# Graph convolution and routed expert feed-forward, pipelined over items

A Trainium2 kernel in raw Bass, and a series of changes to it. Each change is traced through the code, then its result is given.

The kernel runs N + 1 steps; step g does the graph convolution of item g, the feed-forward part of item g - 1 (called f) and the preparation of item g + 1. SP issues loads and stores, PE does matmuls and transposes into eight PSUM banks, ACT and DVE move results out of the banks, many of them as high and low f16 halves, and Pool does small elementwise work and the final add into `outb`. Most SBUF buffers hold one item, and the eight banks are shared in turn by many products, so each reuse needs an order. That order comes from counting semaphores: `wait(eng, s, g, per, k)` waits for g * per + k and emits nothing when that is a plain integer of 0 or less.

## The inputs

The reference program's inputs, by name, type and shape:

~~~text
x: float32 [16, 512, 256]
adj: float32 [16, 512, 512]
L0_gnn_W1: float32 [512, 256]
L0_gnn_b1: float32 [512]
L0_gnn_gamma: float32 [512]
L0_gnn_beta: float32 [512]
L0_gnn_W2: float32 [256, 512]
L0_gnn_b2: float32 [256]
L0_ffn_router_w: float32 [256, 4]
L0_ffn_router_b: float32 [4]
L0_ffn_expert_w: float32 [4, 256, 256]
L0_ffn_expert_b: float32 [4, 256]
L0_ffn_out_w: float32 [256, 256]
L0_ffn_out_b: float32 [256]
L0_ffn_norm_w: float32 [256]
~~~

## The kernel

This version passes the check below. Parts that the changes do not touch are left out, as marked.

~~~python
from contextlib import ExitStack
import concourse.bass as bass
from concourse import mybir
ALU = mybir.AluOpType
ACT = mybir.ActivationFunctionType
F32 = mybir.dt.float32
F16 = mybir.dt.float16
BF16 = mybir.dt.bfloat16
I32 = mybir.dt.int32
X = mybir.AxisListType.X
RMAX = bass.bass_isa.ReduceOp.max
P = 128
EPS_LN = 1e-5
EPS_RMS = 1e-6
XS = 2.0 ** 11
A2S = 2.0 ** -9
HS = 2.0 ** 10
WS = 2.0 ** 13
VS = 2.0 ** -19
def build(nc, x, adj, wrow, w1t, b1, gamma, beta, w2t, b2, rw, rb, ew, eb, ow, ob, nw, out):
    N, C, D = x.shape
    DH = w1t.shape[1]
    NE = ew.shape[1]
    CT, KD, KH = C // P, D // P, DH // P
    CG = 2
    assert (C, D, DH, NE) == (512, 256, 512, 4)
    with ExitStack() as ctx:
        def sb(name, shape, dt):
            return ctx.enter_context(nc.sbuf_tensor(name, shape, dt))
        def sem(name):
            return ctx.enter_context(nc.semaphore(name))
        bank = [ctx.enter_context(nc.psum_tensor(f"bank{i}", [P, 512], F32)) for i in range(8)]
        HT_BANK, A1_BANK, D_BANK, A2_BANK = (0, 2, 3, 1), (0, 2), 4, (3, 1)
        A3_BANK, HNT_BANK, V_BANK, U_BANK, B3_BANK = (0, 2, 3, 1), (4, 0, 4, 0), (1, 2), (3, 4), (1, 4)
        XT_BANK, R_BANK, E_BANK, CT_BANK, O_BANK = (5, 6), 7, (5, 6, 7, 5, 6, 7, 5, 6), (7, 5), (6, 7)
# ... lines 36 to 79 left out
        xbn = sb("xbn", [P, CT, 6], F32)
        xmv = sb("xmv", [P, CT, 2], F32)
        xve, xrs, xnm, xnb = (sb(n, [P, CT], F32) for n in ("xve", "xrs", "xnm", "xnb"))
        xn = sb("xn", [P, CT, D], F32)
        xsh, xsl = sb("xsh", [P, CT, D], F16), sb("xsl", [P, CT, D], F16)
# ... lines 85 to 92 left out
        hmv = sb("hmv", [P, CT, 2], F32)
        hve, hrs, hnm, hnb = (sb(n, [P, CT], F32) for n in ("hve", "hrs", "hnm", "hnb"))
        hn = sb("hn", [P, CT, DH], F32)
        hnth, hntl = sb("hnth", [P, CT, KH * P], F16), sb("hntl", [P, CT, KH * P], F16)
        vh, vl = sb("vh", [P, CT, D], F16), sb("vl", [P, CT, D], F16)
        uh, ul = sb("uh", [P, CT, D], F16), sb("ul", [P, CT, D], F16)
        x1 = sb("x1", [P, CT, D], F32)
        ybn = sb("ybn", [P, CT, 6], F32)
        ymv = sb("ymv", [P, CT, 2], F32)
        yve, yrs, ynm, ynb = (sb(n, [P, CT], F32) for n in ("yve", "yrs", "ynm", "ynb"))
        x1k = sb("x1k", [P, CT, D], F32)
        x2 = sb("x2", [P, CT, D], F32)
        x2o = sb("x2o", [P, CT, D], F32)
        xth, xtl = sb("xth", [P, KD, C], F16), sb("xtl", [P, KD, C], F16)
        spare = sb("spare", [P, 1], F32)
        lg = sb("lg", [P, CT, NE], F32)
        ldf, tie, beat = (sb(n, [P, CT, NE, NE], F32) for n in ("ldf", "tie", "beat"))
        rank, lsel, arg, th, wt, mask = (sb(n, [P, CT, NE], F32) for n in ("rank", "lsel", "arg", "th", "wt", "mask"))
        lsum = sb("lsum", [P, CT], F32)
        silu = sb("silu", [P, 4, 512], F32)
        comb = sb("comb", [P, CT, D], F32)
        cth, ctl = sb("cth", [P, KD, C], F16), sb("ctl", [P, KD, C], F16)
        y = sb("y", [P, CT, D], F32)
        ysq = sb("ysq", [P, D], F32)
        yss, yms, yme, yrr = (sb(n, [P, CT], F32) for n in ("yss", "yms", "yme", "yrr"))
        yf = sb("yf", [P, CT, D], F32)
        outb = sb("outb", [P, CT, D], F32)
        w_in, c_pool, c_dve, c_act, c_pe = (sem(n) for n in ("w_in", "c_pool", "c_dve", "c_act", "c_pe"))
        x_in, adj_in, out_st = sem("x_in"), sem("adj_in"), sem("out_st")
        ht_rdy, a3_rdy, hnt_rdy = sem("ht_rdy"), sem("a3_rdy"), sem("hnt_rdy")
        a1_rdy, a2_rdy, v_rdy, u_rdy, b3_rdy = (sem(n) for n in ("a1_rdy", "a2_rdy", "v_rdy", "u_rdy", "b3_rdy"))
        xt_rdy, ct_rdy, o_rdy = sem("xt_rdy"), sem("ct_rdy"), sem("o_rdy")
        d_rdy, lg_rdy = sem("d_rdy"), sem("lg_rdy")
        e_rdy = sem("e_rdy")
        ht_cp, a1_hi, relu_dn, hn_dn, hnt_hi, u_hi, x2_dn, sq_dn, xn_dn = (
            sem(n) for n in ("ht_cp", "a1_hi", "relu_dn", "hn_dn", "hnt_hi", "u_hi", "x2_dn", "sq_dn", "xn_dn"))
        a2_hi, v_hi, xt_hi, ct_hi = (sem(n) for n in ("a2_hi", "v_hi", "xt_hi", "ct_hi"))
        xs_hi, th_dn = sem("xs_hi"), sem("th_dn")
        silu_dn = sem("silu_dn")
        h_made, be_max, be_dn, xs_lo, xstat, lg_dn, arg_dn, mask_dn = (
            sem(n) for n in ("h_made", "be_max", "be_dn", "xs_lo", "xstat", "lg_dn", "arg_dn", "mask_dn"))
        d_step = sem("d_step")
        r_step = sem("r_step")
        a1_lo, z_dn, hbn_dn, hstat, hnt_lo, u_lo, x1_dn, ybn_dn, xbn_dn, yf_dn = (
            sem(n) for n in ("a1_lo", "z_dn", "hbn_dn", "hstat", "hnt_lo", "u_lo", "x1_dn", "ybn_dn", "xbn_dn", "yf_dn"))
        ystat = sem("ystat")
        a2_lo, v_lo, xt_lo, ct_lo, y_dn = (sem(n) for n in ("a2_lo", "v_lo", "xt_lo", "ct_lo", "y_dn"))
        comb_st = sem("comb_st")
        xrs_st, yrs_st = sem("xrs_st"), sem("yrs_st")
        hrs_st = sem("hrs_st")
        rr_st = sem("rr_st")
        xb_st = sem("xb_st")
        w_cur, x1_kept, x2o_dn = sem("w_cur"), sem("x1_kept"), sem("x2o_dn")
        out_rdy = sem("out_rdy")
        def wait(eng, s, g, per, k):
            v = g * per + k
            if not isinstance(v, int) or v > 0:
                eng.wait_ge(s, v)
        def steps(eng, body, prep):
            body(eng, 0, True, False, True)
            with eng.Fori(1, N - 1) as g:
                body(eng, g, True, True, True)
            body(eng, N - 1, True, True, False)
            body(eng, N, False, True, False)
        block = ctx.enter_context(nc.Block())
        NW = 16 * 16
        @block.sync
        def _(sp):
            sp.dma_start(xin[:, :, :], x[0].rearrange("(t p) d -> p t d", p=P)).then_inc(x_in, 16)
            sp.dma_start(adjin[:, :, :], adj[0].rearrange("(t p) e -> p t e", p=P)).then_inc(adj_in, 16)
            for dst, src in (
                (w2f[:, :, :], w2t.rearrange("(k p) f -> p k f", p=P)),
                (gam[:, :], gamma), (bet[:, :], beta),
                (w1f[:, :, :], w1t.rearrange("(k p) h -> p k h", p=P)),
                (ewf[:, :, :].rearrange("p k (e h) -> p k e h", e=NE), ew.rearrange("(k p) e h -> p k e h", p=P)),
                (owf[:, :, :], ow.rearrange("(k p) h -> p k h", p=P)),
                (rwf[:, :, :], rw.rearrange("(k p) e -> p k e", p=P)),
                (ebrow[:, :], eb), (wf[:, :, :], wrow),
                (b1b[:, :], b1.to_broadcast([P, DH])),
                (b2b[:, 0, :], b2.to_broadcast([P, D])), (obb[:, 0, :], ob.to_broadcast([P, D])),
                (nwb[:, :], nw.to_broadcast([P, D])), (rbb[:, 0, :], rb.to_broadcast([P, NE])),
            ):
                sp.dma_start(dst, src).then_inc(w_in, 16)
            def body(sp, g, conv, ffn, prep):
                if prep:
                    wait(sp, h_made, g, 1, 1)
                    sp.dma_start(adjin[:, :, :], adj[g + 1].rearrange("(t p) e -> p t e", p=P)).then_inc(adj_in, 16)
                    wait(sp, xb_st, g, 2, 2)
                    sp.dma_start(xin[:, :, :], x[g + 1].rearrange("(t p) d -> p t d", p=P)).then_inc(x_in, 16)
                if ffn:
                    f = g - 1
                    for j in range(2):
                        wait(sp, out_rdy, f, 2, j + 1)
                        sp.dma_start(out[f].rearrange("(t p) d -> p t d", p=P)[:, CG * j:CG * j + CG, :],
                                     outb[:, CG * j:CG * j + CG, :]).then_inc(out_st, 16)
            steps(sp, body, None)
            sp.wait_ge(out_st, 32 * N)
        NWEIGHTS = 14
        @block.gpsimd
        def _(gp):
            tt = nc.gpsimd.tensor_tensor
            nc.gpsimd.memset(ident[:, :], 0.0).then_inc(c_pool, 1)
            nc.gpsimd.memset(ident16[:, :], 0.0).then_inc(c_pool, 1)
            nc.gpsimd.memset(tri[:, :, :, :], 1.0).then_inc(c_pool, 1)
            for t, v in ((epsln, EPS_LN), (epsrms, EPS_RMS), (mhalf, -0.5), (mone, -1.0), (invd, 1.0 / D)):
                nc.gpsimd.memset(t[:, :], v).then_inc(c_pool, 1)
            gp.wait_ge(c_pool, 8)
            for m in (ident, ident16):
                gp.affine_select(out=m[:, :], in_=m[:, :], compare_op=ALU.not_equal, fill=1.0, base=0,
                                 pattern=[[-1, P]], channel_multiplier=1).then_inc(c_pool, 1)
            gp.affine_select(out=tri[:, :, :, :], in_=tri[:, :, :, :], compare_op=ALU.is_gt, fill=0.0, base=0,
                             pattern=[[0, CT], [1, NE], [-1, NE]], channel_multiplier=0).then_inc(c_pool, 1)
            def root(stat, mv, ve, rs, nm, nb, sem_st, g, per, k, s, stat_per, stat_k):
                wait(gp, stat, g, stat_per, stat_k)
                tt(ve[:, s], mv[:, s, 1], epsln[:, s], ALU.add).then_inc(sem_st, 1)
                tt(nm[:, s], mv[:, s, 0], mone[:, s], ALU.mult).then_inc(sem_st, 1)
                wait(gp, sem_st, g, per, k + 2)
                tt(rs[:, s], ve[:, s], mhalf[:, s], ALU.pow).then_inc(sem_st, 1)
                wait(gp, sem_st, g, per, k + 3)
                tt(nb[:, s], nm[:, s], rs[:, s], ALU.mult).then_inc(sem_st, 1)
            ALL = slice(0, CT)
            def prep_x(g):
                wait(gp, d_rdy, g - 1, 1, 1)
                root(xstat, xmv, xve, xrs, xnm, xnb, xrs_st, g, 4, 0, ALL, 1, 1)
                nc.gpsimd.tensor_copy(wcur[:, :, :], wparts[:, g, :, :]).then_inc(w_cur, 1)
            def make_xb(g):
                wait(gp, xn_dn, g, 4, 4)
                wait(gp, x1_dn, g - 1, 4, 4)
                tt(xb[:, :, :], xin[:, :, :], xn[:, :, :], ALU.add).then_inc(xb_st, 1)
                wait(gp, xb_st, g, 2, 1)
                tt(xb[:, :, :], xb[:, :, :], b2b[:, :, :], ALU.add).then_inc(xb_st, 1)
            gp.wait_ge(c_dve, 1)
            nc.gpsimd.partition_all_reduce(pmax[:, :], mags[:, :], P, RMAX).then_inc(c_pool, 1)
            gp.wait_ge(c_dve, 2)
            prep_x(0)
            make_xb(0)
            def body(gp, g, conv, ffn, prep):
                f = g - 1
                if ffn:
                    wait(gp, x2_dn, f, 4, 4)
                    if not prep:
                        wait(gp, out_rdy, f - 1, 2, 2)
                    tt(x2o[:, :, :], x2[:, :, :], obb[:, :, :], ALU.add).then_inc(x2o_dn, 1)
                    nc.gpsimd.tensor_copy(x1k[:, :, :], x1[:, :, :]).then_inc(x1_kept, 1)
                if prep:
                    prep_x(g + 1)
                if conv:
                    for t in range(CT):
                        root(hstat, hmv, hve, hrs, hnm, hnb, hrs_st, g, 16, 4 * t, slice(t, t + 1), 4, t + 1)
                if ffn:
                    wait(gp, sq_dn, f, 4, 4)
                    tt(yms[:, :], yss[:, :], invd[:, :], ALU.mult).then_inc(rr_st, 1)
                    wait(gp, rr_st, f, 3, 1)
                    tt(yme[:, :], yms[:, :], epsrms[:, :], ALU.add).then_inc(rr_st, 1)
                    wait(gp, rr_st, f, 3, 2)
                    tt(yrr[:, :], yme[:, :], mhalf[:, :], ALU.pow).then_inc(rr_st, 1)
                if conv:
                    root(ystat, ymv, yve, yrs, ynm, ynb, yrs_st, g, 4, 0, ALL, 1, 1)
                if ffn:
                    for j in range(2):
                        s = slice(CG * j, CG * j + CG)
                        wait(gp, yf_dn, f, 4, CG * j + CG)
                        tt(outb[:, s, :], yf[:, s, :], x1k[:, s, :], ALU.add).then_inc(out_rdy, 1)
                if prep:
                    make_xb(g + 1)
                if ffn:
                    wait(gp, out_st, f, 32, 32)
            steps(gp, body, None)
        @block.scalar
        def _(act):
            af = nc.scalar.activation
            def prep_x(g):
                wait(act, xrs_st, g, 4, 4)
                wait(act, xb_st, g - 1, 2, 2)
                wait(act, xs_lo, g - 1, 1, 1)
                for t in range(CT):
                    af(xn[:, t, :], xin[:, t, :], ACT.Identity, bias=xnb[:, t:t + 1],
                       scale=xrs[:, t:t + 1]).then_inc(xn_dn, 1)
                wait(act, xn_dn, g, 4, 4)
                wait(act, a1_rdy, g - 1, 2, 2)
                af(xsh[:, :, :], xn[:, :, :], ACT.Copy, scale=XS).then_inc(xs_hi, 1)
            act.wait_ge(c_pool, 8)
            af(ysq[:, 0:1], epsln[:, 0:1], ACT.Silu).then_inc(c_act, 1)
            prep_x(0)
            act.wait_ge(c_dve, 3)
            for i, (full, hi) in enumerate(((w1f, w1h), (w2g, w2h), (ewf, ewh), (owf, owh), (rwf, rwh))):
                af(hi[:, :, :], full[:, :, :], ACT.Copy, scale=wsc[:, i:i + 1]).then_inc(c_act, 1)
            def hi_rows(dst, src, t, scale, s_hi):
                af(dst, src, ACT.Copy, scale=scale).then_inc(s_hi, 1)
            def expert(act, f, i):
                wait(act, e_rdy, f, 8, i + 1)
                if i >= 4:
                    wait(act, comb_st, f, 16, 4 * ((i - 4) // 2) + 4)
                af(silu[:, i % 4, :], bank[E_BANK[i]][:, :], ACT.Silu, scale=ksc[:, 2:3]).then_inc(silu_dn, 1)
            def relu(act, g, t):
                wait(act, z_dn, g, 4, t + 1)
                af(r[:, t, :], z[:, t, :], ACT.Relu).then_inc(relu_dn, 1)
            def norm_h(act, g, t):
                wait(act, hrs_st, g, 16, 4 * t + 4)
                af(hn[:, t, :], r[:, t, :], ACT.Identity, bias=hnb[:, t:t + 1],
                   scale=hrs[:, t:t + 1]).then_inc(hn_dn, 1)
            def hnt_part(act, g, t):
                wait(act, hnt_rdy, g, 4, t + 1)
                af(hnth[:, t, :], bank[HNT_BANK[t]][:, :], ACT.Copy, scale=HS).then_inc(hnt_hi, 1)
            def v_part(act, g, j):
                wait(act, v_rdy, g, 2, j + 1)
                af(vh[:, CG * j:CG * j + CG, :], bank[V_BANK[j]][:, :].rearrange("p (t d) -> p t d", t=CG),
                   ACT.Copy, scale=VS).then_inc(v_hi, 1)
            def ct_part(act, f, j):
                wait(act, ct_rdy, f, 2, j + 1)
                af(cth[:, :, 256 * j:256 * j + 256], bank[CT_BANK[j]][:, :].rearrange("p (k c) -> p k c", k=KD),
                   ACT.Copy).then_inc(ct_hi, 1)
            def squares(act, f, j):
                wait(act, y_dn, f, 2, j + 1)
                for t in range(CG * j, CG * j + CG):
                    wait(act, sq_dn, f, 4, t)
                    af(ysq[:, :], y[:, t, :], ACT.Square, accum_out=yss[:, t:t + 1]).then_inc(sq_dn, 1)
            def body(act, g, conv, ffn, prep):
                f = g - 1
                if conv:
                    wait(act, be_max, g - 1, 1, 1)
                    for k in range(CT):
                        wait(act, ht_rdy, g, 4, k + 1)
                        af(ht16[:, k, :], bank[HT_BANK[k]][:, 0:256].bitcast(F16), ACT.Copy,
                           accum_out=deg[:, k:k + 1]).then_inc(ht_cp, 1)
                if ffn:
                    wait(act, yrs_st, f, 4, 4)
                    for t in range(CT):
                        af(x2[:, t, :], x1[:, t, :], ACT.Identity, bias=ynb[:, t:t + 1],
                           scale=yrs[:, t:t + 1]).then_inc(x2_dn, 1)
                if conv:
                    wait(act, be_dn, g, 1, 1)
                    for e in range(CT):
                        if e % CG == 0:
                            wait(act, a1_rdy, g, 2, e // CG + 1)
                        af(a1h[:, e, :], bank[A1_BANK[e // CG]][:, 256 * (e % CG):256 * (e % CG) + 256], ACT.Copy,
                           scale=be[:, e:e + 1]).then_inc(a1_hi, 1)
                if ffn:
                    for j in range(2):
                        wait(act, xt_rdy, f, 2, j + 1)
                        af(xth[:, :, 256 * j:256 * j + 256],
                           bank[XT_BANK[j]][:, :].rearrange("p (k c) -> p k c", k=KD),
# ... lines 335 to 339 left out
                if ffn:
# ... lines 341 to 343 left out
                    expert(act, f, 1)
                if prep:
                    prep_x(g + 1)
                if conv:
# ... lines 348 to 377 left out
                if conv:
                    for e in range(CT):
                        if e % CG == 0:
                            wait(act, u_rdy, g, 2, e // CG + 1)
                        af(uh[:, e, :], bank[U_BANK[e // CG]][:, 256 * (e % CG):256 * (e % CG) + 256], ACT.Copy,
                           scale=be[:, e:e + 1]).then_inc(u_hi, 1)
                if ffn:
                    squares(act, f, 1)
            steps(act, body, None)
        @block.vector
        def _(dve):
            v = nc.vector
            TT, TS, STT = v.tensor_tensor, v.tensor_scalar, v.scalar_tensor_tensor
            own = sem("dve_setup")
            count = [0]
            def done(ins):
                count[0] += 1
                ins.then_inc(own, 1)
                dve.wait_ge(own, count[0])
            def prep_h(g):
                wait(dve, adj_in, g, 16, 16)
                wait(dve, u_rdy, g - 1, 2, 2)
                TS(h16[:, :, :], adjin[:, :, :], 0.0, None, ALU.not_equal).then_inc(h_made, 1)
            def prep_x_stats(g):
                wait(dve, x_in, g, 16, 16)
                for t in range(CT):
                    v.bn_stats(xbn[:, t, :], xin[:, t, :]).then_inc(xbn_dn, 1)
            def prep_x_aggr(g):
                wait(dve, xbn_dn, g, 4, 4)
                wait(dve, xrs_st, g - 1, 4, 4)
                v.memset(spare[:, :], 0.0)
                for t in range(CT):
                    ins = v.bn_aggr(xmv[:, t, :], xbn[:, t, :])
                ins.then_inc(xstat, 1)
            def prep_x_lo(g):
                wait(dve, xs_hi, g, 1, 1)
                STT(xsl[:, :, :], xn[:, :, :], XS, xsh[:, :, :], ALU.mult, ALU.subtract).then_inc(xs_lo, 1)
            prep_h(0)
            prep_x_stats(0)
            prep_x_aggr(0)
            done(v.memset(mags[:, :], 0.0))
            done(v.memset(ones[:, :], 1.0))
            done(v.memset(ebias[:, :], 0.0))
            done(v.memset(vbias[:, :], 0.0))
            dve.wait_ge(w_in, 16 * NWEIGHTS)
# ... lines 423 to 427 left out
            def magnitude(col, src, rows, n, scale):
                done(STT(absbuf[0:rows, 0:n], src, -1.0, src, ALU.mult, ALU.max))
                done(v.reduce_max(mags[0:rows, col:col + 1], absbuf[0:rows, 0:n], X))
                if scale != 1.0:
                    done(TS(mags[0:rows, col:col + 1], mags[0:rows, col:col + 1], scale, None, ALU.mult))
# ... lines 433 to 477 left out
            def combine(f, t):
                for e in range(NE):
                    src = silu[:, (2 * t + e // 2) % 4, D * (e % 2):D * (e % 2) + D]
                    m = mask[:, t, e:e + 1]
                    if e % 2 == 0:
                        wait(dve, silu_dn, f, 8, 2 * t + e // 2 + 1)
                    if e == 0:
                        TS(comb[:, t, :], src, m, None, ALU.mult).then_inc(comb_st, 1)
                    else:
                        wait(dve, comb_st, f, 16, 4 * t + e)
                        STT(comb[:, t, :], src, m, comb[:, t, :], ALU.mult, ALU.add).then_inc(comb_st, 1)
            def z_part(g, t):
                wait(dve, a3_rdy, g, 4, t + 1)
                STT(z[:, t, :], bank[A3_BANK[t]][:, :], dna[:, t:t + 1], b1b[:, :], ALU.mult, ALU.add).then_inc(z_dn, 1)
            def h_stats(g, t):
                wait(dve, relu_dn, g, 4, t + 1)
                v.bn_stats(hbn[:, t, :], r[:, t, :]).then_inc(hbn_dn, 1)
            def h_aggr(g, t):
                v.bn_aggr(hmv[:, t, :], hbn[:, t, :]).then_inc(hstat, 1)
            def hnt_part(g, t):
                wait(dve, hnt_hi, g, 4, t + 1)
                STT(hntl[:, t, :], bank[HNT_BANK[t]][:, :], HS, hnth[:, t, :], ALU.mult, ALU.subtract).then_inc(hnt_lo, 1)
            def v_part(g, j):
                wait(dve, v_hi, g, 2, j + 1)
                s = slice(CG * j, CG * j + CG)
                STT(vl[:, s, :], bank[V_BANK[j]][:, :].rearrange("p (t d) -> p t d", t=CG), VS, vh[:, s, :],
                    ALU.mult, ALU.subtract).then_inc(v_lo, 1)
            def ct_part(f, j):
                wait(dve, ct_hi, f, 2, j + 1)
                s = slice(256 * j, 256 * j + 256)
                TT(ctl[:, :, s], bank[CT_BANK[j]][:, :].rearrange("p (k c) -> p k c", k=KD), cth[:, :, s],
                   ALU.subtract).then_inc(ct_lo, 1)
            def y_part(f, j):
                wait(dve, o_rdy, f, 2, j + 1)
                if j == 0:
                    wait(dve, x2o_dn, f, 1, 1)
                s = slice(CG * j, CG * j + CG)
                STT(y[:, s, :], bank[O_BANK[j]][:, :].rearrange("p (t d) -> p t d", t=CG), ksc[:, 3:4], x2o[:, s, :],
                    ALU.mult, ALU.add).then_inc(y_dn, 1)
            def body(dve, g, conv, ffn, prep):
                f = g - 1
                if conv:
                    wait(dve, ht_cp, g, 4, 4)
                    TS(dmax[:, :], deg[:, :], 1.0, None, ALU.max).then_inc(be_max, 1)
                    wait(dve, be_max, g, 1, 1)
                    v.reciprocal(be[:, :], dmax[:, :]).then_inc(be_dn, 1)
                    for e in range(CT):
                        if e % CG == 0:
                            wait(dve, a1_hi, g, 4, e + CG)
                        STT(a1l[:, e, :], bank[A1_BANK[e // CG]][:, 256 * (e % CG):256 * (e % CG) + 256],
                            be[:, e:e + 1], a1h[:, e, :], ALU.mult, ALU.subtract).then_inc(a1_lo, 1)
                    wait(dve, d_rdy, g, 1, 1)
                    v.reduce_sum(dsum[:, :], bank[D_BANK][:, 0:CT * 4].rearrange("p (t w) -> p t w", w=4)[:, :, 0:3],
                                 X).then_inc(d_step, 1)
                    wait(dve, d_step, g, 6, 1)
                    TS(dclip[:, :], dsum[:, :], 1.2e-38, None, ALU.max).then_inc(d_step, 1)
                    wait(dve, d_step, g, 6, 2)
                    v.reciprocal(drec[:, :], dclip[:, :]).then_inc(d_step, 1)
                    wait(dve, d_step, g, 6, 3)
                    STT(dn[:, :], dsum[:, :], 0.0, drec[:, :], ALU.is_gt, ALU.mult).then_inc(d_step, 1)
                    wait(dve, d_step, g, 6, 4)
                    TS(dna[:, :], dn[:, :], ksc[:, 0:1], None, ALU.mult).then_inc(d_step, 1)
                    TS(dnb[:, :], dn[:, :], ksc[:, 1:2], None, ALU.mult).then_inc(d_step, 1)
# ... lines 541 to 546 left out
                if conv:
                    for k in range(KD):
                        wait(dve, a2_hi, g, 2, k + 1)
                        STT(a2l[:, k, :], bank[A2_BANK[k]][:, :], A2S, a2h[:, k, :], ALU.mult,
                            ALU.subtract).then_inc(a2_lo, 1)
                if prep:
                    prep_x_stats(g + 1)
                if ffn:
# ... lines 555 to 557 left out
                    wait(dve, lg_dn, f, 1, 1)
                    TT(ldf[:, :, :, :], lg[:, :, :].unsqueeze(2).to_broadcast([P, CT, NE, NE]),
                       lg[:, :, :].unsqueeze(3).to_broadcast([P, CT, NE, NE]), ALU.subtract).then_inc(r_step, 1)
                if prep:
                    prep_x_aggr(g + 1)
                if ffn:
                    flat = (lambda t: t[:, :, :, :].rearrange("p t e j -> p (t e j)"))
                    wait(dve, r_step, f, 8, 1)
                    STT(flat(tie), flat(ldf), 0.0, flat(tri), ALU.is_ge, ALU.mult).then_inc(r_step, 1)
                    wait(dve, r_step, f, 8, 2)
                    STT(flat(beat), flat(ldf), 0.0, flat(tie), ALU.is_gt, ALU.max).then_inc(r_step, 1)
                    wait(dve, r_step, f, 8, 3)
                    v.reduce_sum(rank[:, :, :], beat[:, :, :, :], X).then_inc(r_step, 1)
# ... lines 571 to 582 left out
                    combine(f, 0)
                if prep:
                    prep_x_lo(g + 1)
                if conv:
# ... lines 587 to 589 left out
                    z_part(g, 1)
                    h_stats(g, 0)
                    z_part(g, 2)
                    h_stats(g, 1)
                    wait(dve, hbn_dn, g, 4, 1)
                    z_part(g, 3)
                    h_aggr(g, 0)
                    wait(dve, hbn_dn, g, 4, 2)
                    h_stats(g, 2)
                    h_aggr(g, 1)
                    wait(dve, hbn_dn, g, 4, 3)
                    h_stats(g, 3)
                    h_aggr(g, 2)
                    wait(dve, hbn_dn, g, 4, 4)
                    v.memset(spare[:, :], 0.0)
                if ffn:
                    combine(f, 1)
                if conv:
                    h_aggr(g, 3)
                if ffn:
                    combine(f, 2)
                    combine(f, 3)
                if conv:
                    hnt_part(g, 0)
                    hnt_part(g, 1)
                    hnt_part(g, 2)
                    v_part(g, 0)
                    hnt_part(g, 3)
                if ffn:
                    ct_part(f, 0)
                if conv:
                    v_part(g, 1)
                if ffn:
                    ct_part(f, 1)
                    y_part(f, 0)
                if conv:
                    for e in range(CT):
                        if e % CG == 0:
                            wait(dve, u_hi, g, 4, e + CG)
                        STT(ul[:, e, :], bank[U_BANK[e // CG]][:, 256 * (e % CG):256 * (e % CG) + 256],
                            be[:, e:e + 1], uh[:, e, :], ALU.mult, ALU.subtract).then_inc(u_lo, 1)
                if ffn:
                    y_part(f, 1)
                if prep:
                    prep_h(g + 1)
                if conv:
                    wait(dve, xb_st, g, 2, 2)
                    if ffn:
                        wait(dve, x1_kept, f, 1, 1)
                    for j in range(2):
                        wait(dve, b3_rdy, g, 2, j + 1)
                        for t in range(CG * j, CG * j + CG):
                            STT(x1[:, t, :], bank[B3_BANK[j]][:, 256 * (t % CG):256 * (t % CG) + 256],
                                dnb[:, t:t + 1], xb[:, t, :], ALU.mult, ALU.add).then_inc(x1_dn, 1)
                        for t in range(CG * j, CG * j + CG):
                            wait(dve, x1_dn, g, 4, t + 1)
                            v.bn_stats(ybn[:, t, :], x1[:, t, :]).then_inc(ybn_dn, 1)
                if ffn:
                    wait(dve, rr_st, f, 3, 3)
                    for t in range(CT):
                        if t == 1 and conv:
                            wait(dve, ybn_dn, g, 4, 4)
                        STT(yf[:, t, :], y[:, t, :], yrr[:, t:t + 1], nwb[:, :], ALU.mult, ALU.mult).then_inc(yf_dn, 1)
                        if t == 1 and conv:
                            for a in range(CT):
                                ins = v.bn_aggr(ymv[:, a, :], ybn[:, a, :])
                            ins.then_inc(ystat, 1)
                elif conv:
                    wait(dve, ybn_dn, g, 4, 4)
                    v.memset(spare[:, :], 0.0)
                    for a in range(CT):
                        ins = v.bn_aggr(ymv[:, a, :], ybn[:, a, :])
                    ins.then_inc(ystat, 1)
            steps(dve, body, None)
        @block.tensor
        def _(pe):
            mm = nc.tensor.matmul
            def three(outp, lh, ll, rh, rl, first, last):
                mm(outp, lh, rh, start=first, stop=False)
                mm(outp, lh, rl, start=False, stop=False)
                return mm(outp, ll, rh, start=False, stop=last)
            pe.wait_ge(w_in, 16 * NWEIGHTS)
            for k in range(KH):
                ins = mm(bank[0][0:1, 0:D], bet[:, k:k + 1], w2f[:, k, :], start=(k == 0), stop=(k == KH - 1))
            ins.then_inc(c_pe, 1)
            def experts(f, t):
                for p in range(2):
                    i = 2 * t + p
                    b = bank[E_BANK[i]][:, :]
                    if i == 2:
                        wait(pe, lg_dn, f, 1, 1)
                    if i >= 3:
                        wait(pe, silu_dn, f, 8, i - 2)
                    mm(b, ones[:, :], ebias[:, 512 * p:512 * p + 512], start=True, stop=False)
                    for k in range(KD):
# ... lines 685 to 687 left out
            def transposed_h(g, t):
                wait(pe, hn_dn, g, 4, t + 1)
                if t >= 2:
                    wait(pe, hnt_lo, g, 4, t - 1)
                for k in range(KH):
                    ins = nc.tensor.transpose(bank[HNT_BANK[t]][:, P * k:P * k + P], hn[:, t, P * k:P * k + P], ident[:, :])
                ins.then_inc(hnt_rdy, 1)
            def v_tile(g, t):
                wait(pe, hnt_lo, g, 4, t + 1)
                if t == 0:
                    wait(pe, z_dn, g, 4, 4)
                b = bank[V_BANK[t // CG]][:, D * (t % CG):D * (t % CG) + D]
                mm(b, ones[:, :], vbias[:, :], start=True, stop=False)
                for k in range(KH):
                    ins = three(b, hnth[:, t, P * k:P * k + P], hntl[:, t, P * k:P * k + P], w2h[:, k, :], w2l[:, k, :],
                                False, k == KH - 1)
                if t % CG == CG - 1:
                    ins.then_inc(v_rdy, 1)
            def transposed_comb(f, j):
                if j == 0:
                    wait(pe, silu_dn, f, 8, 6)
                wait(pe, comb_st, f, 16, 4 * (CG * j + CG))
                for k in range(KD):
                    for t in range(CG):
                        ins = nc.tensor.transpose(bank[CT_BANK[j]][:, 256 * k + P * t:256 * k + P * t + P],
                                                  comb[:, CG * j + t, P * k:P * k + P], ident[:, :])
                ins.then_inc(ct_rdy, 1)
            def out_product(f, j):
                wait(pe, ct_lo, f, 2, j + 1)
                for t in range(CG * j, CG * j + CG):
                    b = bank[O_BANK[j]][:, D * (t % CG):D * (t % CG) + D]
                    for k in range(KD):
                        ins = three(b, cth[:, k, P * t:P * t + P], ctl[:, k, P * t:P * t + P], owh[:, k, :], owl[:, k, :],
                                    k == 0, k == KD - 1)
                ins.then_inc(o_rdy, 1)
            def incidence(g, banks, weights, hi, lo, s_rdy):
                for e in range(CT):
                    b = bank[banks[e // CG]][:, D * (e % CG):D * (e % CG) + D]
                    for k in range(CT):
                        mm(b, weights[:, k, P * e:P * e + P], hi[:, k, :], start=(k == 0), stop=False)
                        ins = mm(b, weights[:, k, P * e:P * e + P], lo[:, k, :], start=False, stop=(k == CT - 1))
                    if e % CG == CG - 1:
                        ins.then_inc(s_rdy, 1)
            def body(pe, g, conv, ffn, prep):
                f = g - 1
                if conv:
                    wait(pe, h_made, g, 1, 1)
                    for k in range(CT):
                        s, per, n = ((hnt_lo, 4, 4), (v_lo, 2, 2), (u_lo, 4, 2), (x1_dn, 4, 2))[k]
                        wait(pe, s, g - 1, per, n)
                        for c in range(CT):
                            ins = nc.tensor.transpose(bank[HT_BANK[k]][:, 0:256].bitcast(F16)[:, P * c:P * c + P],
                                                      h16[:, c, P * k:P * k + P], ident16[:, :])
                        ins.then_inc(ht_rdy, 1)
                    wait(pe, xs_lo, g, 1, 1)
                    wait(pe, ht_cp, g, 4, 2)
                    incidence(g, A1_BANK, h16, xsh, xsl, a1_rdy)
                    wait(pe, ht_cp, g, 4, 4)
                    wait(pe, w_cur, g, 1, 1)
                    wait(pe, x1_dn, g - 1, 4, 4)
                    for t in range(CT):
                        for k in range(CT):
                            ins = mm(bank[D_BANK][:, 4 * t:4 * t + 3], ht16[:, k, P * t:P * t + P], wcur[:, k, :],
                                     start=(k == 0), stop=(k == CT - 1))
                    ins.then_inc(d_rdy, 1)
                if ffn:
                    for j in range(2):
                        wait(pe, x2_dn, f, 4, CG * j + CG)
                        for k in range(KD):
                            for t in range(CG):
                                ins = nc.tensor.transpose(bank[XT_BANK[j]][:, 256 * k + P * t:256 * k + P * t + P],
                                                          x2[:, CG * j + t, P * k:P * k + P], ident[:, :])
                        ins.then_inc(xt_rdy, 1)
                if conv:
                    wait(pe, a1_lo, g, 4, 4)
                    for d in range(KD):
                        for k in range(CT):
                            mm(bank[A2_BANK[d]][:, :], a1h[:, k, P * d:P * d + P], ht16[:, k, :], start=(k == 0), stop=False)
                            ins = mm(bank[A2_BANK[d]][:, :], a1l[:, k, P * d:P * d + P], ht16[:, k, :], start=False,
                                     stop=(k == CT - 1))
                        ins.then_inc(a2_rdy, 1)
                if ffn:
                    wait(pe, xt_lo, f, 2, 2)
                    for t in range(CT):
                        for k in range(KD):
# ... lines 773 to 776 left out
                if conv:
                    wait(pe, a2_lo, g, 2, 2)
                    for t in range(CT):
                        for k in range(KD):
# ... lines 781 to 801 left out
                if conv:
                    wait(pe, v_lo, g, 2, 2)
                    incidence(g, U_BANK, h16, vh, vl, u_rdy)
                if ffn:
                    out_product(f, 1)
                if conv:
                    wait(pe, u_lo, g, 4, 4)
                    incidence(g, B3_BANK, ht16, uh, ul, b3_rdy)
            pe.wait_ge(c_pool, 11)
            pe.wait_ge(c_dve, 4)
            steps(pe, body, None)
def kernel(x, adj, L0_gnn_W1, L0_gnn_b1, L0_gnn_gamma, L0_gnn_beta, L0_gnn_W2, L0_gnn_b2, L0_ffn_router_w,
           L0_ffn_router_b, L0_ffn_expert_w, L0_ffn_expert_b, L0_ffn_out_w, L0_ffn_out_b, L0_ffn_norm_w):
# ... lines 815 to 817 left out
    def arr(a):
        return np.ascontiguousarray(a)
# ... lines 820 to 842 left out
    args = [nc.dram_tensor(k, a.shape, mybir.dt.from_np(a.dtype), kind="ExternalInput").ap() for k, a in arrays.items()]
    res = nc.dram_tensor("out", (n, c, d), F32, kind="ExternalOutput").ap()
# ... lines 845 to 848 left out
~~~

## The check

Each version is built for the chip and then run in the instruction-level simulator with its race detector on. The run must end, and the outputs must be finite and agree with the reference within bounds. A version can fail by a data race (a PSUM bank conflict among them), a semaphore race, a deadlock, NaN or inf, wrong values, a read of memory that it has not written, or a refusal by the build. The simulator fills memory that was never written with NaN and refuses most reads of bytes that still belong to an earlier tile.

## Change 1, to the kernel above

~~~diff
--- before.py
+++ after.py
@@ -230,8 +230,8 @@
                 f = g - 1
                 if ffn:
                     wait(gp, x2_dn, f, 4, 4)
-                    if not prep:
-                        wait(gp, out_rdy, f - 1, 2, 2)
+                    wait(gp, y_dn, f - 1, 2, 2)
+                    wait(gp, out_rdy, f - 1, 2, 2)
                     tt(x2o[:, :, :], x2[:, :, :], obb[:, :, :], ALU.add).then_inc(x2o_dn, 1)
                     nc.gpsimd.tensor_copy(x1k[:, :, :], x1[:, :, :]).then_inc(x1_kept, 1)
                 if prep:
@@ -252,6 +252,8 @@
                     for j in range(2):
                         s = slice(CG * j, CG * j + CG)
                         wait(gp, yf_dn, f, 4, CG * j + CG)
+                        if j == 0:
+                            wait(gp, out_st, f - 1, 32, 32)
                         tt(outb[:, s, :], yf[:, s, :], x1k[:, s, :], ALU.add).then_inc(out_rdy, 1)
                 if prep:
                     make_xb(g + 1)
@@ -281,7 +283,9 @@
                 af(dst, src, ACT.Copy, scale=scale).then_inc(s_hi, 1)
             def expert(act, f, i):
                 wait(act, e_rdy, f, 8, i + 1)
-                if i >= 4:
+                if i < 4:
+                    wait(act, comb_st, f - 1, 16, 16)
+                else:
                     wait(act, comb_st, f, 16, 4 * ((i - 4) // 2) + 4)
                 af(silu[:, i % 4, :], bank[E_BANK[i]][:, :], ACT.Silu, scale=ksc[:, 2:3]).then_inc(silu_dn, 1)
             def relu(act, g, t):
@@ -304,6 +308,8 @@
                    ACT.Copy).then_inc(ct_hi, 1)
             def squares(act, f, j):
                 wait(act, y_dn, f, 2, j + 1)
+                if j == 0:
+                    wait(act, rr_st, f - 1, 3, 3)
                 for t in range(CG * j, CG * j + CG):
                     wait(act, sq_dn, f, 4, t)
                     af(ysq[:, :], y[:, t, :], ACT.Square, accum_out=yss[:, t:t + 1]).then_inc(sq_dn, 1)
@@ -317,6 +323,7 @@
                            accum_out=deg[:, k:k + 1]).then_inc(ht_cp, 1)
                 if ffn:
                     wait(act, yrs_st, f, 4, 4)
+                    wait(act, x2o_dn, f - 1, 1, 1)
                     for t in range(CT):
                         af(x2[:, t, :], x1[:, t, :], ACT.Identity, bias=ynb[:, t:t + 1],
                            scale=yrs[:, t:t + 1]).then_inc(x2_dn, 1)
@@ -753,6 +760,8 @@
                 if ffn:
                     for j in range(2):
                         wait(pe, x2_dn, f, 4, CG * j + CG)
+                        if j == 1:
+                            wait(pe, y_dn, f - 1, 2, 2)
                         for k in range(KD):
                             for t in range(CG):
                                 ins = nc.tensor.transpose(bank[XT_BANK[j]][:, 256 * k + P * t:256 * k + P * t + P],
~~~

The change adds a `y_dn` wait before the `x2o` add, makes the `out_rdy` wait there independent of `prep`, and adds previous-item waits before writes to `outb`, `silu`, `yss`, `x2` and `XT_BANK[1]`. Two things are to be checked: whether every added wait names a count its producer reaches without waiting on the waiter, and whether each `f - 1` wait is already satisfied when `f` is 0.

On Pool the added waits ask for `y_dn` and `out_rdy` at 2f and `out_st` at 32f. Pool's previous step already ended on `wait(gp, out_st, f, 32, 32)`, which for that item is the same 32f, and those stores waited for `out_rdy` up to 2f, behind `yf` and `y_dn`. On ACT, `comb_st` at 16f needs `silu_dn` up to 8f, `rr_st` at 3f needs `sq_dn` up to 4f, and `x2o_dn` at f needs `x2_dn` up to 4f: all ACT's own work for item f - 1, one step earlier. PE's `y_dn` at 2f needs `o_rdy` at 2f, from `out_product` in PE's earlier step. No producer waits on the waiter's current step.

`wait` computes `v = g * per + k`, and every added call has k equal to per. With f equal to 0 the call passes -1, so v is 0. Inside `Fori` the wait is emitted with that value, and a count that starts at 0 meets it, so the first item is not held.

Verdict: it passes the check.

Result: the version passed the check.

## Change 2, on top of change 1

~~~diff
--- before.py
+++ after.py
@@ -231,7 +231,6 @@
                 if ffn:
                     wait(gp, x2_dn, f, 4, 4)
                     wait(gp, y_dn, f - 1, 2, 2)
-                    wait(gp, out_rdy, f - 1, 2, 2)
                     tt(x2o[:, :, :], x2[:, :, :], obb[:, :, :], ALU.add).then_inc(x2o_dn, 1)
                     nc.gpsimd.tensor_copy(x1k[:, :, :], x1[:, :, :]).then_inc(x1_kept, 1)
                 if prep:
@@ -257,8 +256,6 @@
                         tt(outb[:, s, :], yf[:, s, :], x1k[:, s, :], ALU.add).then_inc(out_rdy, 1)
                 if prep:
                     make_xb(g + 1)
-                if ffn:
-                    wait(gp, out_st, f, 32, 32)
             steps(gp, body, None)
         @block.scalar
         def _(act):
@@ -711,8 +708,6 @@
                 if t % CG == CG - 1:
                     ins.then_inc(v_rdy, 1)
             def transposed_comb(f, j):
-                if j == 0:
-                    wait(pe, silu_dn, f, 8, 6)
                 wait(pe, comb_st, f, 16, 4 * (CG * j + CG))
                 for k in range(KD):
                     for t in range(CG):
~~~

The change removes the Pool waits on `out_rdy` and on `out_st` at the end of a step, and the `silu_dn` wait in `transposed_comb`. Two things are to be checked: whether `transposed_comb(f, 0)` writes bank 7 only after `expert(act, f, 5)` has read it, also in the step without `conv`, and whether the copy into `x1k` follows the previous `outb` add's read of it.

`CT_BANK[0]` and `E_BANK[5]` are both 7. `transposed_comb(f, 0)` now asks only for `comb_st` at 16f + 8; `combine(f, 1)` gets there from `silu_dn` 8f + 4, and `experts` asks for 8f + 5 at i = 7. The read in `expert(act, f, 5)` counts as 8f + 6. In the step without `conv` the write is one count short, a fault that sits behind that step's experts and combines.

The `x1k` copy is met first, at the head of step N. Step N - 1 has `prep` False, so Pool skips `make_xb` and ends on the two `outb` adds, which read `x1k`. Step N waits for `x2_dn` at 4N, which follows the `yrs_st` root issued before those adds, and for `y_dn` at 2N - 2, which precedes `yf`. Neither covers the adds, so the copy's write races the j = 0 add's read. By the Trainium skill's GPSIMD Engine Reference each core finishes its own partitions in turn, so a chip would not be harmed; the race detector demands a wait.

Verdict: it fails with a data race.

Result: the version failed with a data race.

~~~text
RaceCondition: Single-core race (core 0)
WRITE(x1k) without proper synchronization with prior op READ(x1k) which is Pool instruction #555, but this WRITE is only synchronized with Pool instructions through #554.
Prior Instruction I-400 :  PL TensorTensor wait:S[out_st]>=448 out=[dt.float32@outb_set:[[1024, 128], [1, 512]]] in=[dt.float32@yf_set:[[1024, 128], [1, 512]], dt.float32@x1k_set:[[1024, 128], [1, 512]]] op=AluOpType.add  update:S[out_rdy]++1
Current Instruction I-406 :  PL TensorCopy out=[dt.float32@x1k_set:[[1024, 128], [1, 1024]]] in=[dt.float32@x1_set:[[1024, 128], [1, 1024]]]  update:S[x1_kept]++1
~~~

## Change 3, on top of change 1

~~~diff
--- before.py
+++ after.py
@@ -257,8 +257,6 @@
                         tt(outb[:, s, :], yf[:, s, :], x1k[:, s, :], ALU.add).then_inc(out_rdy, 1)
                 if prep:
                     make_xb(g + 1)
-                if ffn:
-                    wait(gp, out_st, f, 32, 32)
             steps(gp, body, None)
         @block.scalar
         def _(act):
@@ -412,7 +410,6 @@
             def prep_x_aggr(g):
                 wait(dve, xbn_dn, g, 4, 4)
                 wait(dve, xrs_st, g - 1, 4, 4)
-                v.memset(spare[:, :], 0.0)
                 for t in range(CT):
                     ins = v.bn_aggr(xmv[:, t, :], xbn[:, t, :])
                 ins.then_inc(xstat, 1)
~~~

The change removes the Pool wait on `out_st` at the end of each step and the `spare` memset ahead of the `bn_aggr` loop in `prep_x_aggr`. Two things are to be checked: whether the remaining waits order every reuse of `outb`, `x1k` and `silu` in the next step, and whether `bn_aggr` reads `xbn` only after all four `bn_stats` writes have completed.

Pool's j = 0 add into `outb` stands behind `wait(gp, out_st, f - 1, 32, 32)`, a count of 32f: two stores of 16 for each of the f earlier items. The j = 1 add is issued after that same wait. The `x1k` copy stands behind `out_rdy` at 2f, reached when both adds of item f - 1, which read `x1k`, have completed. `expert` writes slots 0 to 3 after `comb_st` 16f, the end of all four `combine` calls of item f - 1; i = 4 and 5 wait for 16f + 4, and i = 6 and 7 for 16f + 8. Each reuse has a wait of its own, so the wait at the step's end added nothing.

`prep_x_stats` issues four `bn_stats`, each adding one to `xbn_dn` on completion. `prep_x_aggr` opens with `wait(dve, xbn_dn, g, 4, 4)`, that is 4g + 4, and 4 for the first item. `xrs_st` at 4g shows that Pool has read the old `xmv`. The memset wrote only `spare`; the count alone holds `bn_aggr` behind all four writes.

Verdict: it passes the check.

Result: the version passed the check.

## Change 4, to the kernel above

~~~diff
--- before.py
+++ after.py
@@ -255,8 +255,6 @@
                         tt(outb[:, s, :], yf[:, s, :], x1k[:, s, :], ALU.add).then_inc(out_rdy, 1)
                 if prep:
                     make_xb(g + 1)
-                if ffn:
-                    wait(gp, out_st, f, 32, 32)
             steps(gp, body, None)
         @block.scalar
         def _(act):
~~~

The change removes the Pool engine's wait on `out_st` at the end of each step that has `ffn`. Two things are to be checked: whether each add into `outb` starts only after the previous item's store has read those rows, and whether the reuse of `silu`, `x2o` and `x1k` in the next step is ordered by waits other than the removed one.

SP's store reads `outb` and adds 16 to `out_st`; Pool's add for the next item writes the same bytes. That add waits for `yf_dn` at 4f + 2, a DVE count fed by `rr_st`, `sq_dn` and `y_dn` of item f. `out_rdy` counts adds, before a store starts. While `prep` is True, the load of `x[g + 1]` queues behind the stores of item f - 1, and DVE waits for it in `prep_x_stats` ahead of `yf`; by the Trainium skill's DMA: Bandwidth & Descriptors, a later completion on one engine's queue means the earlier read is over. Step N - 1 has `prep` False and issues no load. Its j = 0 add overwrites `outb` with the j = 0 store of item N - 3 unordered.

The other buffers hold. `squares(act, f, 1)` ends ACT's step behind `y_dn`, so the next `silu` and `x2` writes, and the `x2o` add behind `x2_dn`, follow the old reads. For `x1k`, `make_xb` waits on `xb_st` after the adds, and `out_rdy` at 2f serves steps without `prep`. The race on `outb` stands.

Verdict: it fails with a data race.

Result: the version failed with a data race.

~~~text
RaceCondition: Single-core race (core 0)
WRITE(outb) without proper synchronization with prior op READ(outb) that updates out_st to 432, but this WRITE only waited on out_st >= 416. The prior op is SDMA packets on HWDGE queue of SP (qSPDynamicHW) engines 0,1,2,3,4,5,6,7,8,9,10,11,12,13,14,15 (#72 on engine 0).
Prior Instruction I-106 :  SP DMACopy out=[dt.float32@out_set:R[SP_tmp_104][[256, 128], [32768, 2], [1, 256]], R64[SP_bcreg1_lo:SP_bcreg1_hi]] in=[dt.float32@outb_set:[[1024, 128], [256, 2], [1, 256]], R64[SP_bcreg1_lo:SP_bcreg1_hi]] queue=qSPDynamicHW mode=Copy oob_is_err=True cce_op=AluOpType.bypass single_packet=False ant_dge_precooked=True  update:S[out_st]+=16
[cut]
~~~

## Change 5, to the kernel above

~~~diff
--- before.py
+++ after.py
@@ -601,7 +601,6 @@
                     h_stats(g, 3)
                     h_aggr(g, 2)
                     wait(dve, hbn_dn, g, 4, 4)
-                    v.memset(spare[:, :], 0.0)
                 if ffn:
                     combine(f, 1)
                 if conv:
~~~

The change removes the memset of `spare` that follows the last `hbn_dn` wait in the vector engine's body. Two things are to be checked: whether `h_aggr(g, 3)` reads `hbn` only after `h_stats(g, 3)` has completed in the first step, where no `combine` stands between, and whether that order also holds in the steps where `combine(f, 1)` follows the wait.

In step 0 DVE issues `h_stats(g, 3)`, `h_aggr(g, 2)` and then `wait(dve, hbn_dn, g, 4, 4)`. Each `h_stats` adds one to `hbn_dn` when its `bn_stats` completes, so with g = 0 the count is 4 only after all four have written `hbn`. With `ffn` False, `h_aggr(g, 3)` is next in the stream and reads `hbn[:, 3, :]`, the slot covered by the fourth increment. The semaphore holds the read back, and the memset, which wrote only `spare`, had no part in it.

In a step with `ffn` the count is 4g + 4 and `combine(f, 1)` follows the wait. Its instructions read `silu` and `mask` and update `comb`, not `hbn`. DVE's queue is strict FIFO, so `h_aggr(g, 3)`, issued after the combine, is also behind the wait; the combine's `silu_dn` and `comb_st` waits can only delay it further. `spare` keeps 0.0 from the memset in `prep_x_aggr(0)`, so its contents are the same without this write. The order holds in every step.

Verdict: it passes the check.

Result: the version passed the check.

## Change 6, on top of change 1

~~~diff
--- before.py
+++ after.py
@@ -283,9 +283,7 @@
                 af(dst, src, ACT.Copy, scale=scale).then_inc(s_hi, 1)
             def expert(act, f, i):
                 wait(act, e_rdy, f, 8, i + 1)
-                if i < 4:
-                    wait(act, comb_st, f - 1, 16, 16)
-                else:
+                if i >= 4:
                     wait(act, comb_st, f, 16, 4 * ((i - 4) // 2) + 4)
                 af(silu[:, i % 4, :], bank[E_BANK[i]][:, :], ACT.Silu, scale=ksc[:, 2:3]).then_inc(silu_dn, 1)
             def relu(act, g, t):
@@ -323,7 +321,6 @@
                            accum_out=deg[:, k:k + 1]).then_inc(ht_cp, 1)
                 if ffn:
                     wait(act, yrs_st, f, 4, 4)
-                    wait(act, x2o_dn, f - 1, 1, 1)
                     for t in range(CT):
                         af(x2[:, t, :], x1[:, t, :], ACT.Identity, bias=ynb[:, t:t + 1],
                            scale=yrs[:, t:t + 1]).then_inc(x2_dn, 1)
@@ -760,8 +757,6 @@
                 if ffn:
                     for j in range(2):
                         wait(pe, x2_dn, f, 4, CG * j + CG)
-                        if j == 1:
-                            wait(pe, y_dn, f - 1, 2, 2)
                         for k in range(KD):
                             for t in range(CG):
                                 ins = nc.tensor.transpose(bank[XT_BANK[j]][:, 256 * k + P * t:256 * k + P * t + P],
~~~

The change removes three previous-item waits: `comb_st` in `expert`, `x2o_dn` before the writes of `x2`, and `y_dn` before the transposes into `XT_BANK[1]`. Two things are to be checked: whether `expert` overwrites `silu` slots 0 to 3 only after the previous item's `combine` reads, and whether the transposes into bank 6 start only after `y_part` has read it for the previous item.

`combine(f, 2)` and `combine(f, 3)` are the last readers of slots 0 to 3. ACT ends each step that has `ffn` with `squares(act, f, 1)`, which for item f - 1 waits for `y_dn` at 2f. That count needs `o_rdy` at 2f, so `out_product(f, 1)` of that item has passed `ct_lo`, behind `ct_hi` and `ct_rdy`; and `transposed_comb` with j = 1 had waited for `comb_st` at 16(f - 1) + 16 = 16f. All sixteen combine instructions are complete before ACT enters the next step, so the next `expert` writes follow them.

`XT_BANK[1]` and `O_BANK[0]` are both 6, and `y_part` with j = 0 reads that bank. The transposes with j = 1 wait for `x2_dn` at 4f + 4. ACT writes those `x2` tiles after the same `squares` wait on `y_dn` 2f, so bank 6 has been read. The removed `x2o_dn` wait guarded `x2` itself: Pool's add reads it, and `y_part` with j = 0 waits for `x2o_dn` of its item before adding to `y_dn`. ACT's wait on 2f therefore covers that read too.

Verdict: it passes the check.

Result: the version passed the check.

## Change 7, on top of change 3

~~~diff
--- before.py
+++ after.py
@@ -104,7 +104,6 @@
         x2 = sb("x2", [P, CT, D], F32)
         x2o = sb("x2o", [P, CT, D], F32)
         xth, xtl = sb("xth", [P, KD, C], F16), sb("xtl", [P, KD, C], F16)
-        spare = sb("spare", [P, 1], F32)
         lg = sb("lg", [P, CT, NE], F32)
         ldf, tie, beat = (sb(n, [P, CT, NE, NE], F32) for n in ("ldf", "tie", "beat"))
         rank, lsel, arg, th, wt, mask = (sb(n, [P, CT, NE], F32) for n in ("rank", "lsel", "arg", "th", "wt", "mask"))
@@ -212,8 +211,8 @@
                 tt(nb[:, s], nm[:, s], rs[:, s], ALU.mult).then_inc(sem_st, 1)
             ALL = slice(0, CT)
             def prep_x(g):
+                root(xstat, xmv, xve, xrs, xnm, xnb, xrs_st, g, 4, 0, ALL, 1, 1)
                 wait(gp, d_rdy, g - 1, 1, 1)
-                root(xstat, xmv, xve, xrs, xnm, xnb, xrs_st, g, 4, 0, ALL, 1, 1)
                 nc.gpsimd.tensor_copy(wcur[:, :, :], wparts[:, g, :, :]).then_inc(w_cur, 1)
             def make_xb(g):
                 wait(gp, xn_dn, g, 4, 4)
@@ -229,11 +228,11 @@
             def body(gp, g, conv, ffn, prep):
                 f = g - 1
                 if ffn:
+                    wait(gp, ystat, f, 1, 1)
+                    nc.gpsimd.tensor_copy(x1k[:, :, :], x1[:, :, :]).then_inc(x1_kept, 1)
                     wait(gp, x2_dn, f, 4, 4)
                     wait(gp, y_dn, f - 1, 2, 2)
-                    wait(gp, out_rdy, f - 1, 2, 2)
                     tt(x2o[:, :, :], x2[:, :, :], obb[:, :, :], ALU.add).then_inc(x2o_dn, 1)
-                    nc.gpsimd.tensor_copy(x1k[:, :, :], x1[:, :, :]).then_inc(x1_kept, 1)
                 if prep:
                     prep_x(g + 1)
                 if conv:
@@ -282,7 +281,7 @@
             def expert(act, f, i):
                 wait(act, e_rdy, f, 8, i + 1)
                 if i < 4:
-                    wait(act, comb_st, f - 1, 16, 16)
+                    wait(act, comb_st, f - 1, 16, 4 * ((i + 4) // 2) + 4)
                 else:
                     wait(act, comb_st, f, 16, 4 * ((i - 4) // 2) + 4)
                 af(silu[:, i % 4, :], bank[E_BANK[i]][:, :], ACT.Silu, scale=ksc[:, 2:3]).then_inc(silu_dn, 1)
@@ -307,7 +306,7 @@
             def squares(act, f, j):
                 wait(act, y_dn, f, 2, j + 1)
                 if j == 0:
-                    wait(act, rr_st, f - 1, 3, 3)
+                    wait(act, rr_st, f - 1, 3, 1)
                 for t in range(CG * j, CG * j + CG):
                     wait(act, sq_dn, f, 4, t)
                     af(ysq[:, :], y[:, t, :], ACT.Square, accum_out=yss[:, t:t + 1]).then_inc(sq_dn, 1)
@@ -526,8 +525,7 @@
                     wait(dve, be_max, g, 1, 1)
                     v.reciprocal(be[:, :], dmax[:, :]).then_inc(be_dn, 1)
                     for e in range(CT):
-                        if e % CG == 0:
-                            wait(dve, a1_hi, g, 4, e + CG)
+                        wait(dve, a1_hi, g, 4, e + 1)
                         STT(a1l[:, e, :], bank[A1_BANK[e // CG]][:, 256 * (e % CG):256 * (e % CG) + 256],
                             be[:, e:e + 1], a1h[:, e, :], ALU.mult, ALU.subtract).then_inc(a1_lo, 1)
                     wait(dve, d_rdy, g, 1, 1)
@@ -605,7 +603,6 @@
                     h_stats(g, 3)
                     h_aggr(g, 2)
                     wait(dve, hbn_dn, g, 4, 4)
-                    v.memset(spare[:, :], 0.0)
                 if ffn:
                     combine(f, 1)
                 if conv:
@@ -628,8 +625,7 @@
                     y_part(f, 0)
                 if conv:
                     for e in range(CT):
-                        if e % CG == 0:
-                            wait(dve, u_hi, g, 4, e + CG)
+                        wait(dve, u_hi, g, 4, e + 1)
                         STT(ul[:, e, :], bank[U_BANK[e // CG]][:, 256 * (e % CG):256 * (e % CG) + 256],
                             be[:, e:e + 1], uh[:, e, :], ALU.mult, ALU.subtract).then_inc(u_lo, 1)
                 if ffn:
@@ -660,7 +656,7 @@
                             ins.then_inc(ystat, 1)
                 elif conv:
                     wait(dve, ybn_dn, g, 4, 4)
-                    v.memset(spare[:, :], 0.0)
+                    v.memset(ldf[:, 0, 0, 0:1], 0.0)
                     for a in range(CT):
                         ins = v.bn_aggr(ymv[:, a, :], ybn[:, a, :])
                     ins.then_inc(ystat, 1)
@@ -708,8 +704,6 @@
                 if t % CG == CG - 1:
                     ins.then_inc(v_rdy, 1)
             def transposed_comb(f, j):
-                if j == 0:
-                    wait(pe, silu_dn, f, 8, 6)
                 wait(pe, comb_st, f, 16, 4 * (CG * j + CG))
                 for k in range(KD):
                     for t in range(CG):
@@ -757,8 +751,7 @@
                 if ffn:
                     for j in range(2):
                         wait(pe, x2_dn, f, 4, CG * j + CG)
-                        if j == 1:
-                            wait(pe, y_dn, f - 1, 2, 2)
+                        wait(pe, y_dn, f - 1, 2, j + 1)
                         for k in range(KD):
                             for t in range(CG):
                                 ins = nc.tensor.transpose(bank[XT_BANK[j]][:, 256 * k + P * t:256 * k + P * t + P],
~~~

The change drops `spare`, moves the `x1k` copy behind `ystat`, loosens several waits to finer counts, and removes the `out_rdy` wait and the `silu_dn` wait in `transposed_comb`. Two things are to be checked: whether `transposed_comb(f, 0)` writes bank 7 only after `expert(act, f, 5)` has read it, and whether the `x1k` copy follows the previous `outb` add's read.

`transposed_comb(f, 0)` writes bank 7 after `comb_st` 16f + 8, which rests on `silu_dn` 8f + 4; `experts` asks for 8f + 5 at i = 7, while the read in `expert(act, f, 5)` counts as 8f + 6. In the step without `conv` this is one short. The `x1k` copy in step N waits for `ystat` at N, a count Pool's `root` had already passed before the previous `outb` adds, so their read is uncovered. Both faults need `ffn`, which step 0 lacks.

Step 0 breaks earlier. `A1_BANK` is (0, 2), so e = 0 and e = 1 share bank 0, in columns 0 to 255 and 256 to 511, on all 128 partitions. ACT waits for `a1_rdy` at e = 0 and goes straight on to e = 1, adding one to `a1_hi` each time. DVE now waits for e + 1, so at count 1 its `a1l` read of bank 0 runs beside ACT's read for e = 1. The hardware does not arbitrate two engines on one bank and quadrant. The per-tile `u_hi` wait repeats this on bank 3, later in the step.

Verdict: it fails with a data race.

Result: the version failed with a data race.

~~~text
PsumBankConflict: PSUM bank conflict (core 0): DVE READ(bank0) and the earlier Activation READ(bank0) both use PSUM bank 0, partitions 0-31, and nothing orders them: the earlier instruction is Activation instruction #17 and engine DVE is only synchronized with Activation instructions through #16. Two engines may not access one 2048-byte PSUM bank within the same 32-partition quadrant at the same time, reads included and whether or not their bytes overlap (here partitions 0-127 on Activation and 0-127 on DVE): the bank is one single-ported RAM per partition and the hardware does not arbitrate. On trn2 the NEFF runs to completion and NRT reports TRAINIUM_NC_ERROR_TYPE_PSUM_COLLISION (NRT_EXEC_COMPLETED_WITH_ERR, code 1004), a colliding read can return corrupted data and a colliding Activation or DVE write is mostly dropped; measured for every pairing of a PE write, an Activation read or write and a DVE read or write in one block, clean across quadrants and across banks. Order the two with a semaphore wait, or put them on different banks. (neuron-cc's scheduler fences such pairs, in a pass concourse does not run; Tile serializes the accesses to each PSUM bank.)
[cut]
~~~

## Change 8, to the kernel above

~~~diff
--- before.py
+++ after.py
@@ -230,8 +230,7 @@
                 f = g - 1
                 if ffn:
                     wait(gp, x2_dn, f, 4, 4)
-                    if not prep:
-                        wait(gp, out_rdy, f - 1, 2, 2)
+                    wait(gp, y_dn, f - 1, 2, 2)
                     tt(x2o[:, :, :], x2[:, :, :], obb[:, :, :], ALU.add).then_inc(x2o_dn, 1)
                     nc.gpsimd.tensor_copy(x1k[:, :, :], x1[:, :, :]).then_inc(x1_kept, 1)
                 if prep:
@@ -304,6 +303,8 @@
                    ACT.Copy).then_inc(ct_hi, 1)
             def squares(act, f, j):
                 wait(act, y_dn, f, 2, j + 1)
+                if j == 0:
+                    wait(act, rr_st, f - 1, 3, 3)
                 for t in range(CG * j, CG * j + CG):
                     wait(act, sq_dn, f, 4, t)
                     af(ysq[:, :], y[:, t, :], ACT.Square, accum_out=yss[:, t:t + 1]).then_inc(sq_dn, 1)
@@ -317,6 +318,7 @@
                            accum_out=deg[:, k:k + 1]).then_inc(ht_cp, 1)
                 if ffn:
                     wait(act, yrs_st, f, 4, 4)
+                    wait(act, x2o_dn, f - 1, 1, 1)
                     for t in range(CT):
                         af(x2[:, t, :], x1[:, t, :], ACT.Identity, bias=ynb[:, t:t + 1],
                            scale=yrs[:, t:t + 1]).then_inc(x2_dn, 1)
@@ -704,8 +706,6 @@
                 if t % CG == CG - 1:
                     ins.then_inc(v_rdy, 1)
             def transposed_comb(f, j):
-                if j == 0:
-                    wait(pe, silu_dn, f, 8, 6)
                 wait(pe, comb_st, f, 16, 4 * (CG * j + CG))
                 for k in range(KD):
                     for t in range(CG):
@@ -753,6 +753,8 @@
                 if ffn:
                     for j in range(2):
                         wait(pe, x2_dn, f, 4, CG * j + CG)
+                        if j == 1:
+                            wait(pe, y_dn, f - 1, 2, 2)
                         for k in range(KD):
                             for t in range(CG):
                                 ins = nc.tensor.transpose(bank[XT_BANK[j]][:, 256 * k + P * t:256 * k + P * t + P],
~~~

The change replaces the Pool `out_rdy` wait with one on `y_dn`, adds previous-item waits on `rr_st`, `x2o_dn` and `y_dn`, and removes the `silu_dn` wait in `transposed_comb`. Two things are to be checked: whether bank 7 is written by `transposed_comb(f, 0)` only after `expert(act, f, 5)` has read it, and whether the `x1k` copy follows the previous `outb` add's read.

`CT_BANK[0]` is 7, and so is `E_BANK[5]`. The read in `expert(act, f, 5)` is counted as `silu_dn` 8f + 6. `transposed_comb(f, 0)` now waits for `comb_st` at 16f + 8 alone; `combine(f, 1)` gets there from `silu_dn` 8f + 4. PE's `experts` asks for i - 2, so 8f + 5 at i = 7. ACT starts expert 5 once `e_rdy` is 8f + 6 and `comb_st` is 16f + 4, which `combine(f, 0)` gives. In step N, without `conv`, PE can thus have 8f + 5 and 16f + 8 in hand and write the transposes into bank 7 before ACT has finished reading it. Both cover all partitions, and the Trainium skill's PSUM page says such a pair is not arbitrated and the colliding read returns wrong data.

The `x1k` copy is in order. Pool's previous step ended on `wait(gp, out_st, f, 32, 32)`, which for item f - 1 means 32f. SP's second store of that item waited for `out_rdy` at 2f, so both adds had finished reading `x1k`. The fault is the unordered write to bank 7.

Verdict: it fails with a data race.

Result: the version failed with a data race.

~~~text
PsumBankConflict: PSUM bank conflict (core 0): Activation READ(bank7) and the earlier PE WRITE(bank7) both use PSUM bank 7, partitions 0-31, and nothing orders them: the earlier instruction is PE instruction #5672 and engine Activation is only synchronized with PE instructions through #5654. Two engines may not access one 2048-byte PSUM bank within the same 32-partition quadrant at the same time, reads included and whether or not their bytes overlap (here partitions 0-127 on PE and 0-127 on Activation): the bank is one single-ported RAM per partition and the hardware does not arbitrate. On trn2 the NEFF runs to completion and NRT reports TRAINIUM_NC_ERROR_TYPE_PSUM_COLLISION (NRT_EXEC_COMPLETED_WITH_ERR, code 1004), a colliding read can return corrupted data and a colliding Activation or DVE write is mostly dropped; measured for every pairing of a PE write, an Activation read or write and a DVE read or write in one block, clean across quadrants and across banks. Order the two with a semaphore wait, or put them on different banks. (neuron-cc's scheduler fences such pairs, in a pass concourse does not run; Tile serializes the accesses to each PSUM bank.)
[cut]
~~~
